# A change to a kernel

A Trainium2 kernel in raw Bass. Each change is traced through the code before it is run; then its result is given, and at the end why.

## The inputs

From the reference program:

~~~python
kernel_name = 'mk_seq_postln_d2_jaxref_r8_50f977'
~~~

The reference program's inputs, by name, type and shape:

~~~text
L0_attn_x: float32 [8, 512, 128]
L0_attn_Wq: float32 [128, 128]
L0_attn_Wm: float32 [128, 128]
L0_attn_W1: float32 [128, 256]
L0_attn_W2: float32 [256, 128]
L0_attn_g1: float32 [128]
L0_attn_b1: float32 [128]
L0_attn_g2: float32 [128]
L0_attn_b2: float32 [128]
L0_ffn_router_w: float32 [64, 128]
L0_ffn_w_gate: float32 [64, 128, 96]
L0_ffn_w_up: float32 [64, 128, 96]
L0_ffn_w_down: float32 [64, 96, 128]
L0_ffn_ws_gate_up: float32 [128, 192]
L0_ffn_ws_down: float32 [96, 128]
L1_attn_ln_w: float32 [128]
L1_attn_ln_b: float32 [128]
L1_attn_Wh: float32 [128, 512]
L1_attn_bh: float32 [512]
L1_attn_Wqk: float32 [128, 128]
L1_attn_bqk: float32 [128]
L1_attn_qk_w: float32 [4, 128]
L1_attn_qk_b: float32 [4, 128]
L1_attn_rel_table: float32 [32]
L1_attn_Wout: float32 [256, 128]
L1_attn_bout: float32 [128]
L1_ffn_Wg: float32 [8, 128]
L1_ffn_W1: float32 [8, 512, 128]
L1_ffn_b1: float32 [8, 512]
L1_ffn_Wo: float32 [128, 256]
L1_ffn_bo: float32 [128]
~~~

## The kernel

This version passes the check below. Parts that the changes do not touch are left out, as marked.

~~~python
import numpy as np
import concourse.bass as bass
from concourse import mybir
from contextlib import ExitStack
F32 = mybir.dt.float32
F32R = mybir.dt.float32r
I32 = mybir.dt.int32
U32 = mybir.dt.uint32
ALU = mybir.AluOpType
ACT = mybir.ActivationFunctionType
AX = mybir.AxisListType
P = 128
B, L, D = 8, 512, 128
T = B * L
NT = L // P
PAIRS = B // 2
EPS = 1e-5
H0, DH = 8, 16
ATTN_EPS = 1e-6
E0, K0N, F0, CAP = 64, 8, 96, 64
EP = E0 // 2
EP_EARLY = 12
AHEAD = 8
ROW = D + E0
NKEY = T * K0N
NEG = -3.0e38
STRUCK = 3.0e38
G, HID, QK = 32, 256, 128
BIAS_SCALE = float(QK) ** 0.5
NBUCKET, MAXDIST = 32, 128
E1, H1 = 8, 256
# ... lines 32 to 39 stand in the diff
def bcast_mid(ap, n):
    return ap.unsqueeze(1).broadcast_to([ap.shape[0], n, ap.shape[1]])
def bucket_runs():
    exact = NBUCKET // 2
    runs = []
    for n in range(G):
        if n < exact:
            b = n
        else:
            b = exact + int(np.float32(np.log(np.float32(n) / np.float32(exact))) / np.float32(np.log(MAXDIST / exact))
                            * np.float32(NBUCKET - exact))
            b = min(b, NBUCKET - 1)
        if runs and runs[-1][2] == b:
            runs[-1] = (runs[-1][0], runs[-1][1] + 1, b)
        else:
# ... lines 55 to 58 left out
class StageA:
    N = B
    N_WEIGHTS = 10
    def __init__(self, sb, sem, where):
        self.b = b = {}
        def k(name, shape, dt=F32):
            b[name] = sb("a_" + name, shape, dt, where=where)
        k("Wq", [P, D]); k("Wm", [P, D]); k("W1", [P, 2 * D]); k("W2", [P, 2, D]); k("rw", [E0, D]); k("rwT", [P, E0])
# ... lines 67 to 69 left out
        k("tri", [P, P]); k("tri_r", [P, P], F32R); k("tok", [1, L]); k("tok_r", [1, L], F32R); k("one", [1, P]); k("one_r", [1, P], F32R)
        k("offs", [P, PAIRS]); k("mhalf", [P, 2 * NT]); k("eps", [P, 2 * NT])
        for u in range(2):
            k(f"x{u}", [P, NT * D]); k(f"r{u}", [P, NT * D]); k(f"xw{u}", [P, NT, ROW]); k(f"ex{u}", [P, NT * E0]); k(f"lg{u}", [P, NT * E0])
# ... lines 74 to 77 left out
        k("top", [P, NT, 8]); k("zap", [P, NT * E0]); k("mask", [P, NT, 2, E0]); k("maskT", [P, L], F32R); k("esum", [P, NT])
        self.s = {n: sem("a_" + n) for n in """weights consts setup_pe setup_act setup_dve
            xT_mm xT_sb q_mm negq eq q_sb feat_sb featT_mm featT_sb kv_mm kvs_sb num_mm z_step msg_sb msgT_mm msgT_sb
            hT_mm m2_mm hT_sb sqm_sb var_m l_mm lg_mlp_mm sql_sb var_l var_eps rstd r_half r_step add st3 mv3 rstd3_step
            x1_sb x1T_mm x1T_kept lgt_mm lg_sb pick d_sb ex_sb mask_sb w_sb maskT_mm maskT_sb rank_mm key_sb""".split()}
# ... lines 83 to 85 left out
    def seq(n):
        return n // 2 + PAIRS * (n % 2)
    def stored(self, eng):
        for u in range(2):
            eng.wait_ge(self.xw_stored[u], 32 * PAIRS)
    def consts(self, pool):
        g, b, s, nc = self.nc.gpsimd, self.b, self.s, self.nc
        c = [0]
        def chain(ins):
            c[0] += 1
            ins.then_inc(s["consts"], 1)
            pool.wait_ge(s["consts"], c[0])
# ... lines 98 to 102 left out
        chain(g.affine_select(out=hm, in_=hm, compare_op=ALU.is_ge, fill=0.0, base=0, pattern=[[-DH, H0], [0, DH]], channel_multiplier=1))
        chain(g.affine_select(out=hm, in_=hm, compare_op=ALU.is_ge, fill=0.0, base=DH - 1, pattern=[[DH, H0], [0, DH]], channel_multiplier=-1))
        chain(g.affine_select(out=hi, in_=hi, compare_op=ALU.is_ge, fill=0.0, base=0, pattern=[[-DH, H0]], channel_multiplier=1))
        chain(g.affine_select(out=hi, in_=hi, compare_op=ALU.is_ge, fill=0.0, base=DH - 1, pattern=[[DH, H0]], channel_multiplier=-1))
# ... lines 107 to 112 left out
        chain(g.affine_select(out=b["tri"][:, :], in_=b["tri"][:, :], compare_op=ALU.is_ge, fill=0.0, base=0, pattern=[[1, P]], channel_multiplier=-1))
        chain(g.memset(b["tri"][0:E0, E0:P], 0.0))
        chain(g.tensor_copy(b["tri_r"][:, :], b["tri"][:, :]))
        g.iota(b["tok"][:, :], pattern=[[-K0N, L]], base=0, channel_multiplier=0, allow_small_or_imprecise_dtypes=True)
        chain(g.memset(b["one"][:, :], 1.0))
        g.tensor_copy(b["tok_r"][:, :], b["tok"][:, :])
        chain(g.tensor_copy(b["one_r"][:, :], b["one"][:, :]))
        for u in range(2):
            ins = g.iota(b["offs"][u * E0:(u + 1) * E0, :], pattern=[[-K0N * L, PAIRS]], base=NKEY + 1 - K0N * L * PAIRS * u, channel_multiplier=0,
# ... lines 122 to 145 left out
    def store(self, sp, n):
        u, at = n % 2, self.seq(n)
# ... lines 148 to 150 left out
        sp.dma_start(self.table_view[at], xw[:, :, :]).then_inc(self.xw_stored[u], 16)
        sp.dma_start(self.base_rows[:, at], xw[:, :, 0:D]).then_inc(self.xw_stored[u], 16)
# ... lines 153 to 188 left out
    def act(self, act):
        a, b, s, bank = self.nc.scalar, self.b, self.s, self.bank
        def setup_transposed():
# ... lines 192 to 194 left out
            a.copy(b["rwT"][:, :], bank[5][:, 0:E0]).then_inc(s["setup_act"], 1)
# ... lines 196 to 204 left out
        for k in range(self.N + 3):
# ... lines 206 to 221 left out
            if 0 <= n < self.N:
                act.wait_ge(s["hT_mm"], 2 * n + 1)
                if n:
                    act.wait_ge(s["lg_mlp_mm"], n)
# ... lines 226 to 262 left out
            if 0 <= n < self.N and n % 2:
                act.wait_ge(s["maskT_mm"], n // 2 + 1)
                if n > 1:
                    act.wait_ge(s["key_sb"], n // 2)
                a.copy(b["maskT"][:, :], bank[1][:, :]).then_inc(s["maskT_sb"], 1)
            n = k - 2
            if 0 <= n < self.N:
                at = self.seq(n)
                act.wait_ge(s["x1T_mm"], n + 1)
                a.copy(self.x1T_all[:, at * L:(at + 1) * L], bank[0][:, :]).then_inc(s["x1T_kept"], 1)
            if k + 1 < self.N:
                copy_xT(k + 1)
            if 0 <= n < self.N:
# ... lines 276 to 278 left out
                a.copy(b[f"lg{n % 2}"][:, :], bank[5][:, 0:NT * E0]).then_inc(s["lg_sb"], 1)
# ... lines 280 to 285 left out
    def dve(self, dve):
        v, b, s, bank, pair = self.nc.vector, self.b, self.s, self.bank, self.pair
        def setup():
            dve.wait_ge(s["weights"], 16 * self.N_WEIGHTS)
            v.tensor_reduce(b["wmu"][:, 0:1], b["Wm"][:, :], AX.X, ALU.add)
            v.tensor_reduce(b["wmu"][:, 1:3], b["W2"][:, :, :], AX.X, ALU.add).then_inc(s["setup_dve"], 1)
# ... lines 292 to 294 left out
            v.tensor_scalar(b["Wmc"][:, :], b["Wm"][:, :], b["wmu"][:, 0:1], None, ALU.subtract)
            for h in range(2):
                ins = v.tensor_scalar(b["W2c"][:, h, :], b["W2"][:, h, :], b["wmu"][:, 1 + h:2 + h], None, ALU.subtract)
# ... lines 298 to 301 left out
        for k in range(self.N + 3):
            n = k
            if n < self.N:
                dve.wait_ge(s["eq"], n + 1)
                if n:
                    dve.wait_ge(s["kv_mm"], n)
                v.scalar_tensor_tensor(out=b["feat"][:, :], in0=bank[2][:, :], scalar=0.0, in1=b["e"][:, :], op0=ALU.max, op1=ALU.add).then_inc(s["feat_sb"], 1)
                if n == 0:
                    setup()
                    dve.wait_ge(s["consts"], self.consts_first)
            n = k - 2
            if 0 <= n < self.N:
                r = b[f"r{n % 2}"]
                dve.wait_ge(s["add"], 2 * n + 2)
                for j in range(NT):
                    ins = v.bn_stats(b["st3"][:, 6 * j:6 * j + 6], r[:, j * D:(j + 1) * D])
                ins.then_inc(s["st3"], 1)
# ... lines 319 to 342 stand in the diff
                if n:
                    dve.wait_ge(s["num_mm"], n)
                v.tensor_tensor(b["kvs"][:, 0:D], bank[7][:, 0:D], b["headmask"][:, 0:D], ALU.mult)
                v.tensor_scalar(b["kvs"][:, D:D + H0], b["headmask"][:, D:D + H0], bank[7][:, D:D + 1], None, ALU.mult).then_inc(s["kvs_sb"], 1)
            if 0 <= m < self.N:
                dve.wait_ge(s["pick"], 5 * m + 2)
# ... lines 349 to 354 stand in the diff
                if n:
                    dve.wait_ge(s["var_eps"], n)
                v.tensor_reduce(b["var"][:, 0:NT], b["sqm"][:, :].rearrange("p (j d) -> p j d", d=D), AX.X, ALU.add).then_inc(s["var_m"], 1)
            if 0 <= m < self.N:
                dve.wait_ge(s["ex_sb"], m + 1)
                dve.wait_ge(s["mask_sb"], m + 1)
                v.tensor_tensor(ex, ex, b["mask"][:, :, m % 2, :], ALU.mult).then_inc(s["pick"], 1)
            if 0 <= n < self.N:
                dve.wait_ge(s["sql_sb"], n + 1)
                v.tensor_reduce(b["var"][:, NT:2 * NT], b["sql"][:, :].rearrange("p (j d) -> p j d", d=D), AX.X, ALU.add).then_inc(s["var_l"], 1)
            if 0 <= m < self.N:
                dve.wait_ge(s["pick"], 5 * m + 3)
                v.tensor_reduce(b["esum"][:, :], ex, AX.X, ALU.add).then_inc(s["pick"], 1)
                dve.wait_ge(s["pick"], 5 * m + 4)
                v.reciprocal(b["esum"][:, :], b["esum"][:, :]).then_inc(s["pick"], 1)
                dve.wait_ge(s["pick"], 5 * m + 5)
                if m >= 2:
                    dve.wait_ge(self.xw_stored[m % 2], 32 * (m // 2))
                v.tensor_tensor(b[f"xw{m % 2}"][:, :, D:ROW], ex, bcast_last(b["esum"][:, :], E0), ALU.mult).then_inc(s["w_sb"], 1)
            n = k
            if n < self.N:
                num = pair[3][:, :, 0:2 * (D + H0)].rearrange("p b (t c) -> p b t c", c=D + H0)
                msg = b["msg"][:, :].rearrange("p (b t c) -> p b t c", b=2, t=2)
                dve.wait_ge(s["num_mm"], n + 1)
                v.tensor_scalar(b["z"][:, :, :, :], num[:, :, :, D:D + H0], ATTN_EPS, None, ALU.add).then_inc(s["z_step"], 1)
                dve.wait_ge(s["z_step"], 2 * n + 1)
                v.reciprocal(b["z"][:, :, :, :], b["z"][:, :, :, :]).then_inc(s["z_step"], 1)
                dve.wait_ge(s["z_step"], 2 * n + 2)
                if n:
                    dve.wait_ge(s["msgT_mm"], n)
                for x in range(2):
# ... lines 386 to 392 stand in the diff
                dve.wait_ge(s["rank_mm"], i + 1)
# ... lines 394 to 400 stand in the diff
                for name, bk, at in (("m", 3, 0), ("l", 4, NT)):
                    if name == "l":
                        dve.wait_ge(s["add"], 2 * n + 1)
                    for j in range(NT):
# ... lines 405 to 410 stand in the diff
            for j in range(NT):
                ins = t.transpose(dst[:, j * P:(j + 1) * P], src(j), ident[:, :])
            return ins
        def tile(name):
            return lambda j: b[name][:, j * D:(j + 1) * D]
        def x_transpose(n):
            self.wait_x(pe, n)
            transposes(bank[1], tile(f"x{n % 2}")).then_inc(s["xT_mm"], 1)
        def setup_transposes():
            pe.wait_ge(s["weights"], 16 * self.N_WEIGHTS)
            t.transpose(bank[4][:, 0:D], b["Wm"][:, :], ident[:, :]).then_inc(s["setup_pe"], 1)
            t.transpose(bank[5][:, 0:E0], b["rw"][:, :], ident[0:E0, 0:E0]).then_inc(s["setup_pe"], 1)
        def setup_fold():
            pe.wait_ge(s["setup_act"], 1)
            t.matmul(bank[4][:, 2 * D:4 * D], b["WmT"][:, :], b["W1"][:, :], start=True, stop=True).then_inc(s["setup_pe"], 1)
        pe.wait_ge(self.ident_ready, 1)
        x_transpose(0)
        for k in range(self.N + 3):
            n = k
            if n < self.N:
# ... lines 431 to 433 left out
                if n >= 5 and n % 2:
                    pe.wait_ge(s["key_sb"], (n - 3) // 2)
# ... lines 436 to 441 left out
            if 0 <= n < self.N:
# ... lines 443 to 446 left out
                if n >= 2:
                    pe.wait_ge(s["lg_sb"], n - 1)
# ... lines 449 to 471 left out
            if 0 <= n < self.N:
# ... lines 473 to 482 left out
                ins.then_inc(s["lg_mlp_mm"], 1)
# ... lines 484 to 513 left out
            if 0 <= n < self.N:
                at = self.seq(n)
# ... lines 516 to 518 left out
                else:
                    pe.wait_ge(s["lg_sb"], n)
                if n == 0:
                    pe.wait_ge(s["setup_act"], 2)
                for j in range(NT):
                    ins = t.matmul(bank[5][:, j * E0:(j + 1) * E0], self.x1T_all[:, at * L + j * P:at * L + (j + 1) * P], b["rwT"][:, :], start=True, stop=True)
                ins.then_inc(s["lgt_mm"], 1)
            n = k
            if n < self.N:
                pe.wait_ge(s["msg_sb"], n + 1)
                if n >= 2:
                    pe.wait_ge(s["x1T_kept"], n - 1)
                transposes(bank[0], tile("msg")).then_inc(s["msgT_mm"], 1)
class StageC:
    def __init__(self, nc, sb, sem):
        self.nc = nc
        keep = {}
        def k(name, shape, dt=F32):
            keep[name] = sb("c_" + name, shape, dt)
        k("rows", [NROWS, D]); k("cols", [P, NROWS]); k("whqk", [P, 2 * HID + QK])
        k("wh_hi", [P, 2 * HID + QK], F32R); k("wh_lo", [P, 2 * HID + QK], F32R)
        k("bias_row", [1, 2 * HID + QK]); k("last", [1, P]); k("shift", [P, P])
        k("quadw", [P, 2]); k("quadb", [P, 2])
# ... lines 542 to 548 stand in the diff
        self.sem = sem
        self.setup_loaded = sem("c_setup_loaded")
        self.setup_skew = sem("c_setup_skew")
        self.setup_pool = sem("c_setup_pool")
        self.act_setup = sem("c_setup_act")
        self.setup_cols = sem("c_setup_cols")
        self.w1_loaded = sem("c_w1_loaded")
        self.n_loads = 18
    def buffers(self, sb):
        b = {}
        def k(name, shape, dt=F32):
            b[name] = sb("c_" + name, shape, dt)
        k("c", [P, NT, K0N * D]); k("y", [P, NT * D])
        k("w1_hi", [P, E1, 2 * H1], F32R); k("w1_lo", [P, E1, 2 * H1], F32R)
        for u in range(2):
# ... lines 564 to 566 left out
            k(f"acc{u}", [P, NT, H1]); k(f"comb{u}", [P, NT * E1]); k(f"csum{u}", [P, NT])
# ... lines 568 to 575 left out
        for n in ("top", "dif", "s1", "s2", "zap"):
            k(n, [P, NT * E1])
# ... lines 578 to 580 left out
        self.s = {n: self.sem("c_" + n) for n in """pad w1_mm w1_hi w1_lo first_sum sum_step y st_r mv_r rz_step z zT_mm zh zl
            v_mm gate_mm x2 sig5 prod5 quads diag_mm t1 t2 atd off_mm off2 av_mm go w_mm y3 st_a mv_a rs_step rf_step rs_a x3
            x3T_mm x3h x3l lg_mm gate_step sig_d u_mm sig g acc accT_mm accT out_mm bo4 y4 st_f mv_f rs_f outb relu ml""".split()}
# ... lines 584 to 608 left out
    def setup_pool_early(self, pool):
        g, k = self.nc.gpsimd, self.k
        c = [0]
        def chain(ins):
            c[0] += 1
            ins.then_inc(self.setup_pool, 1)
            pool.wait_ge(self.setup_pool, c[0])
# ... lines 616 to 618 left out
        ins = g.tensor_scalar(k["ext"][:, G - 1:G - 1 + exact], k["rel"][:, 0:exact], BIAS_SCALE, None, ALU.mult)
# ... lines 620 to 625 left out
        self.pool_masked = c[0]
        chain(g.memset(k["ltmask"][:, :], 0.0))
        for q in range(P // G - 1):
            chain(g.memset(k["ltmask"][q * G:(q + 1) * G, (q + 1) * G:P], 1.0))
        g.memset(k["mhalf"][:, :], -0.5)
        g.memset(k["eps"][:, :], EPS)
        chain(g.memset(k["last"][:, :], 0.0))
        chain(g.memset(k["last"][:, P - 1:P], 1.0))
        chain(g.tensor_copy(k["shift"][:, :], self.ident[:, :]))
        chain(g.affine_select(out=k["shift"][:, 0:P - 1], in_=k["shift"][:, 0:P - 1], compare_op=ALU.not_equal, fill=-1.0, base=1 - P,
                              pattern=[[0, P - 1]], channel_multiplier=1))
        chain(g.tensor_scalar(k["wg8c"][:, :], k["wg8"][:, :], k["wg8"][:, D - 1:D], None, ALU.subtract))
        self.pool_consts = c[0]
        self.pool_chain = chain
        self.pool_c = c
# ... lines 641 to 646 stand in the diff
            ins = g.tensor_tensor(k["w1n"][:, c, 0:D - 1], k["w1n"][:, c, 0:D - 1], bcast_last(k["w127"][:, c], D - 1), ALU.subtract)
        chain(ins)
    def setup_pool_scale(self, pool):
        g, k, chain = self.nc.gpsimd, self.k, self.pool_chain
        cols = k["cols"]
        pool.wait_ge(self.act_setup, 1)
        g.tensor_scalar(k["shift"][:, 0:P - 1], k["shift"][:, 0:P - 1], cols[:, 0:1], None, ALU.mult)
        chain(g.tensor_copy(k["shift"][:, P - 1:P], cols[:, 1:2]))
        self.pool_shift = self.pool_c[0]
        pool.wait_ge(self.act_setup, 2)
        chain(g.tensor_copy(k["wh_hi"][:, :], k["whqk"][:, :]))
        chain(g.tensor_copy(k["w1n"][:, :, D - 1], cols[:, 21:53]))
        self.pool_w1 = self.pool_c[0]
    def setup_pool_late(self, pool):
        g, k, chain = self.nc.gpsimd, self.k, self.pool_chain
        cols = k["cols"]
# ... lines 663 to 670 stand in the diff
        self.pool_done = self.pool_c[0]
    def setup_pe(self, pe):
        t, k, bank = self.nc.tensor, self.k, self.bank
        pe.wait_ge(self.setup_loaded, 16 * self.n_loads)
        pe.wait_ge(self.setup_pool, self.pool_consts)
        t.transpose(bank[3][:, 0:NROWS], k["rows"][:, :], self.ident[0:NROWS, 0:NROWS])
        t.transpose(bank[3][:, 64:64 + E1], k["wg8c"][:, :], self.ident[0:E1, 0:E1])
        for h in range(2):
            ins = t.transpose(bank[3][:, 128 + h * D:128 + (h + 1) * D], k["wo"][:, h * P:(h + 1) * P], self.ident[:, :])
        ins.then_inc(self.setup_cols, 1)
        pe.wait_ge(self.setup_pool, self.pool_shift)
        for dst, c in ((bank[7][:, 0:2 * HID], slice(0, 2 * HID)), (bank[3][:, 384:384 + QK], slice(2 * HID, 2 * HID + QK))):
            t.matmul(dst, k["shift"][:, :], k["whqk"][:, c], start=True, stop=False)
            ins = t.matmul(dst, k["last"][:, :], k["bias_row"][:, c], start=False, stop=True)
        ins.then_inc(self.setup_cols, 1)
    def setup_act(self, act):
# ... lines 687 to 689 left out
        a.copy(k["wgT"][:, :], bank[3][:, 64:64 + E1])
# ... lines 691 to 731 left out
    def pool(self, pool):
        g, b, s, k = self.nc.gpsimd, self.b, self.s, self.k
        def rstd(name, n, step, at, done):
            var = b["mv_" + name][:, :].rearrange("p (j t) -> p j t", t=2)[:, :, 1]
            pool.wait_ge(s["mv_" + name], n)
            g.tensor_tensor(b["rs_" + name][:, :], var, k["eps"][:, :], ALU.add).then_inc(s[step], 1)
            pool.wait_ge(s[step], at)
# ... lines 739 to 752 left out
        def body(pool, ur, ua, r=None, a=None, f=None, t=None):
# ... lines 754 to 778 left out
            if r is not None:
# ... lines 780 to 794 left out
                g.tensor_tensor(x2, y3d, bcast_last(mean, D), ALU.subtract).then_inc(s["rz_step"], 1)
# ... lines 796 to 807 left out
    def act(self, act):
        a_, b, s, k, bank = self.nc.scalar, self.b, self.s, self.k, self.bank
        cols, SIG = k["cols"], ACT.Sigmoid
        X, Y, Z = bank[5], bank[6], bank[7]
# ... lines 812 to 815 left out
        def gate(a, step, src):
            if step >= 2:
                act.wait_ge(s["prod5"], 5 * a + (step - 1))
            a_.activation(b[f"sgt{step % 2}"][:, :], src[:, :], SIG).then_inc(s["sig5"], 1)
# ... lines 820 to 824 left out
        def body(act, ur, ua, r=None, a=None, f=None, t=None):
            uf = ur
            for q in range(2 * E1):
                if f is not None:
                    sig(f, q)
                if a is not None and q == AT["gate"]:
                    act.wait_ge(s["gate_mm"], 3 * a + 1)
                    gate(a, 0, X)
# ... lines 833 to 836 left out
                if a is not None:
                    if q == AT["zT"]:
                        act.wait_ge(s["zT_mm"], a + 1)
                        a_.copy(b["zh"][0:P - 1, :], X[0:P - 1, :]).then_inc(s["zh"], 1)
                    if q == AT["gate"]:
                        act.wait_ge(s["gate_mm"], 3 * a + 2)
                        gate(a, 1, Z)
                    if q == AT["v"]:
                        act.wait_ge(s["v_mm"], 2 * a + 1)
                        gate(a, 3, Z)
# ... lines 847 to 853 left out
                        ins.then_inc(s["quads"], 1)
                    if q == AT["gate2"]:
                        act.wait_ge(s["gate_mm"], 3 * a + 3)
                        gate(a, 2, X)
                    if q == AT["sim"]:
                        act.wait_ge(s["off_mm"], 2 * a + 1)
                        a_.copy(b["off1"][:, :], Z[:, :])
                        act.wait_ge(s["t1"], a + 1)
                        a_.activation(b["rl"][:, :, :], b["t"][:, :, :], ACT.Relu).then_inc(s["relu"], 1)
                        act.wait_ge(s["relu"], a + 1)
                        a_.activation(b["rl"][:, :, :], b["rl"][:, :, :], ACT.Square).then_inc(s["t2"], 1)
                    if q == AT["off"]:
                        act.wait_ge(s["off_mm"], 2 * a + 2)
                        a_.copy(b["off2"][:, :], X[:, 0:256]).then_inc(s["off2"], 1)
                    if q == AT["x3T"]:
# ... lines 869 to 875 stand in the diff
                    act.wait_ge(s["rz_step"], 9 * r + 5)
                    for j in range(NT):
                        c = slice(j * D, (j + 1) * D)
                        ins = a_.activation(b[f"z{ur}"][:, c], b["y"][:, c], ACT.Identity, scale=b["rq"][:, j:j + 1], bias=b["nm"][:, j:j + 1])
                    ins.then_inc(s["z"], 1)
        self.bodies(act, body)
    def dve(self, dve):
        v, b, s, k, bank = self.nc.vector, self.b, self.s, self.k, self.bank
        cols = k["cols"]
        X, Y, Z = bank[5], bank[6], bank[7]
        def stats(name, src, n):
            st = b["st_" + name][:, :].rearrange("p (j t) -> p j t", t=6)
            mv = b["mv_" + name][:, :].rearrange("p (j t) -> p j t", t=2)
            for j in range(NT):
                ins = v.bn_stats(st[:, j, :], src[:, j * D:(j + 1) * D])
            ins.then_inc(s["st_" + name], 1)
            dve.wait_ge(s["st_" + name], n)
            v.memset(self.landing(), 0.0)
# ... lines 894 to 897 left out
        def w1_low(q):
            dve.wait_ge(s["w1_hi"], q + 1)
            v.tensor_tensor(b["w1_lo"][:, q, :], bank[q % 4][:, :], b["w1_hi"][:, q, :].bitcast(F32), ALU.subtract).then_inc(s["w1_lo"], 1)
# ... lines 901 to 916 left out
        v.memset(self.landing(), 0.0)
# ... lines 918 to 920 left out
        for u in range(2):
            v.memset(self.landing(), 0.0).then_inc(self.out_stored[u], 16)
        dve.wait_ge(self.setup_pool, self.pool_done)
        dve.wait_ge(s["pad"], 2)
        def norm(name, dst, src, rs, done):
            mv = b["mv_" + name][:, :].rearrange("p (j t) -> p j t", t=2)
            for j in range(NT):
                ins = v.tensor_scalar(dst[:, j * D:(j + 1) * D], src[:, j * D:(j + 1) * D], mv[:, j, 0:1], rs[:, j:j + 1], ALU.subtract, ALU.mult)
            if done is not None:
                ins.then_inc(done, 1)
        def prod(a, step, src, dst):
            dve.wait_ge(s["sig5"], 5 * a + (step + 1))
            v.tensor_tensor(dst, src[:, :], b[f"sgt{step % 2}"][:, :], ALU.mult).then_inc(s["prod5"], 1)
        def unit(f, uf, q):
# ... lines 935 to 938 left out
            if jj == 0 and e == 1 and not first(f):
                dve.wait_ge(s["acc"], 7 * f)
            dst = b[f"acc{uf}"] if e == 0 else b[f"g{e % 2}"]
            for x in range(2):
                j = 2 * jj + x
                ins = v.scalar_tensor_tensor(out=dst[:, j, :], in0=self.pair[q % 2][:, x, 0:H1], scalar=b[f"comb{uf}"][:, j * E1 + e:j * E1 + e + 1],
                                             in1=b[f"sg{q % 2}"][:, x, :], op0=ALU.mult, op1=ALU.mult)
            ins.then_inc(s["g"], 1)
        def gating(a, ua, step):
            def t3(ap):
                return ap.rearrange("p (j e) -> p j e", e=E1)
            n = NT * E1
            lg, inv, mask, em, zsum = (Z[:, n * i:n * i + n] for i in range(5))
            top, s1 = t3(b["top"][:, :]), t3(b["s1"][:, :])
# ... lines 953 to 986 stand in the diff
            uf = ur
            for q in range(2 * E1):
                if f is not None:
                    if q == 0:
                        dve.wait_ge(s["gate_step"], GATE_STEPS * f + GATE_STEPS)
                    unit(f, uf, q)
                if a is not None and q == AT["x3"]:
                    dve.wait_ge(s["rs_a"], a + 1)
                    norm("a", b[f"x3{ua}"], X, b["rs_a"], s["x3"])
                if t is not None:
                    if q == AT["y4"]:
                        csum, T = b[f"csum{ua}"], bank[4]
                        v.tensor_reduce(csum[:, :], b[f"comb{ua}"][:, :].rearrange("p (j e) -> p j e", e=E1), AX.X, ALU.add).then_inc(s["bo4"], 1)
                        dve.wait_ge(s["bo4"], 3 * t + 1)
                        dve.wait_ge(s["out_mm"], t + 1)
                        v.memset(self.landing(), 0.0)
# ... lines 1003 to 1009 left out
                        v.memset(self.landing(), 0.0)
# ... lines 1011 to 1015 left out
                if a is not None:
                    if q == AT["zT"]:
                        dve.wait_ge(s["zh"], a + 1)
                        v.tensor_tensor(b["zl"][0:P - 1, :], X[0:P - 1, :], b["zh"][0:P - 1, :].bitcast(F32), ALU.subtract).then_inc(s["zl"], 1)
                    if q == AT["gate"]:
                        prod(a, 0, X, b["gateT"][:, 0, :])
                        prod(a, 1, Z, b["qkT"][:, :])
                    if q == AT["v"]:
                        prod(a, 3, Z, b["v"][:, 2:4, :].rearrange("p j e -> p (j e)"))
                        prod(a, 4, Y, b["v"][:, 0:2, :].rearrange("p j e -> p (j e)"))
                    if q == AT["gate2"]:
                        prod(a, 2, X, b["gateT"][:, 1, :])
                    if q == AT["sim"]:
                        dve.wait_ge(s["diag_mm"], a + 1)
                        t_, ml = b["t"][:, :, :], Y[:, :].rearrange("p (j i) -> p j i", i=P)
                        v.tensor_tensor(t_, X[:, :].rearrange("p (j i) -> p j i", i=P), bcast_mid(k["biasT"][:, :], NT), ALU.add).then_inc(s["t1"], 1)
# ... lines 1032 to 1037 left out
                    if q == AT["av"]:
                        for h, src in ((0, Y), (1, Z)):
                            dve.wait_ge(s["av_mm"], 2 * a + (h + 1))
                            v.tensor_tensor(b["goT"][:, h, :], src[:, :], b["gateT"][:, h, :], ALU.mult).then_inc(s["go"], 1)
                    if q == AT["w"]:
                        dve.wait_ge(s["x2"], a + 1)
                        dve.wait_ge(s["w_mm"], a + 1)
                        v.tensor_tensor(X[:, :], b[f"x2{ua}"][:, :], X[:, :], ALU.add).then_inc(s["y3"], 1)
                        dve.wait_ge(s["y3"], a + 1)
                        v.memset(self.landing(), 0.0)
                        stats("a", X, a + 1)
                    if q == AT["x3T"]:
                        dve.wait_ge(s["x3h"], a + 1)
                        v.tensor_tensor(b[f"x3l{ua}"][0:P - 1, :], Y[0:P - 1, :], b[f"x3h{ua}"][0:P - 1, :].bitcast(F32), ALU.subtract).then_inc(s["x3l"], 1)
                    for step in GATING.get(q, ()):
                        gating(a, ua, step)
                if r is not None and q == AT["y"] and not first(r):
                    dve.wait_ge(s["y"], r + 1)
                    v.memset(self.landing(), 0.0)
                    stats("r", b["y"], r + 1)
        self.bodies(dve, body)
    def pe(self, pe):
        t, b, s, k, bank = self.nc.tensor, self.b, self.s, self.k, self.bank
        X, Y, Z = bank[5], bank[6], bank[7]
        ident = self.ident
        def split3(dst, w_hi, w_lo, x_hi, x_lo, start=True, stop=True):
            t.matmul(dst, w_hi, x_hi, start=start, stop=False)
            t.matmul(dst, w_hi, x_lo, start=False, stop=False)
            return t.matmul(dst, w_lo, x_hi, start=False, stop=stop)
# ... lines 1067 to 1075 left out
        def up(f, uf, q):
# ... lines 1077 to 1081 left out
            for x in range(2):
                j = 2 * jj + x
                tok = slice(j * P, (j + 1) * P)
                ins = split3(self.pair[q % 2][:, x, :], b[f"x3h{uf}"][:, tok], b[f"x3l{uf}"][:, tok], b["w1_hi"][:, e, :], b["w1_lo"][:, e, :])
            ins.then_inc(s["u_mm"], 1)
        def body(pe, ur, ua, r=None, a=None, f=None, t=None):
# ... lines 1088 to 1091 left out
            for q in range(2 * E1):
                if f is not None:
                    up(f, uf, q)
                if a is not None and q == AT["zT"]:
                    pe.wait_ge(s["z"], a + 1)
                    for j in range(NT):
                        ins = t.transpose(X[:, j * P:(j + 1) * P], b[f"z{ua}"][:, j * D:(j + 1) * D], ident[:, :])
                    ins.then_inc(s["zT_mm"], 1)
                if a is not None and q == AT["gate"]:
                    pe.wait_ge(s["zl"], a + 1)
                    split3(X[:, :], hi[:, HID:HID + P], lo[:, HID:HID + P], zh[:, :], zl[:, :]).then_inc(s["gate_mm"], 1)
                if a is not None and q == AT["gate"]:
                    if not first(a):
                        pe.wait_ge(s["gate_step"], GATE_STEPS * a)
                    split3(Z[:, :], hi[:, 2 * HID:], lo[:, 2 * HID:], zh[:, :], zl[:, :]).then_inc(s["gate_mm"], 1)
# ... lines 1107 to 1123 left out
                if a is not None:
                    if q == AT["v"]:
                        pe.wait_ge(s["prod5"], 5 * a + 2)
                        for j in (2, 3, 0, 1):
                            dst = (Y, Z)[j // 2][:, (j % 2) * HID:(j % 2 + 1) * HID]
                            tok = slice(j * P, (j + 1) * P)
                            ins = split3(dst, zh[:, tok], zl[:, tok], hi[:, 0:HID], lo[:, 0:HID])
                            if j % 2:
                                ins.then_inc(s["v_mm"], 1)
                    if q == AT["gate2"]:
                        pe.wait_ge(s["prod5"], 5 * a + 1)
                        split3(X[:, :], hi[:, HID + P:2 * HID], lo[:, HID + P:2 * HID], zh[:, :], zl[:, :]).then_inc(s["gate_mm"], 1)
                    if q == AT["sim"]:
                        pe.wait_ge(s["quads"], a + 1)
                        pe.wait_ge(s["prod5"], 5 * a + 5)
                        for j in range(NT):
                            tok = slice(j * P, (j + 1) * P)
                            t.matmul(X[:, tok], b["qk"][:, tok], b["qq"][:, tok], start=True, stop=True)
                            ins = t.matmul(Y[:, tok], b["lk"][:, tok], b["lq"][:, tok], start=True, stop=True)
                        ins.then_inc(s["diag_mm"], 1)
                        t.matmul(Z[:, 0:384], b["lk"][:, 0:P], b["lq"][:, P:L], start=True, stop=True)
                        t.matmul(Z[:, 384:512], b["lk"][:, 2 * P:3 * P], b["lq"][:, 3 * P:L], start=True, stop=True).then_inc(s["off_mm"], 1)
                    if q == AT["off"]:
                        pe.wait_ge(s["t1"], a + 1)
                        t.matmul(X[:, 0:256], b["lk"][:, P:2 * P], b["lq"][:, 2 * P:L], start=True, stop=True).then_inc(s["off_mm"], 1)
                    if q == AT["av"]:
                        pe.wait_ge(s["atd"], a + 1)
                        pe.wait_ge(s["off2"], a + 1)
                        for h, dst in ((0, Y), (1, Z)):
                            c = slice(h * P, (h + 1) * P)
                            t.matmul(dst[:, P:L], b["v"][:, 0, c], b["off1"][:, 0:384], start=True, stop=False, skip_group_check=True)
                            t.matmul(dst[:, 0:P], b["v"][:, 0, c], b["t"][:, 0, :], start=False, stop=False, skip_group_check=True)
                            t.matmul(dst[:, 2 * P:L], b["v"][:, 1, c], b["off2"][:, 0:256], start=False, stop=False, skip_group_check=True)
                            t.matmul(dst[:, 3 * P:L], b["v"][:, 2, c], b["off1"][:, 384:512], start=False, stop=False, skip_group_check=True)
                            for j in range(1, NT):
                                ins = t.matmul(dst[:, j * P:(j + 1) * P], b["v"][:, j, c], b["t"][:, j, :], start=False, stop=(j == NT - 1), skip_group_check=True)
                            ins.then_inc(s["av_mm"], 1)
                    if q == AT["w"]:
                        pe.wait_ge(s["go"], 2 * a + 2)
                        for j in range(NT):
                            for h in range(2):
                                ins = t.matmul(X[:, j * D:(j + 1) * D], b["goT"][:, h, j * P:(j + 1) * P], k["wout"][:, h, :], start=(h == 0), stop=(h == 1))
                        ins.then_inc(s["w_mm"], 1)
                    if q == AT["x3T"]:
                        pe.wait_ge(s["x3"], a + 1)
                        for j in range(NT):
                            ins = t.transpose(Y[:, j * P:(j + 1) * P], b[f"x3{ua}"][:, j * D:(j + 1) * D], ident[:, :])
                        ins.then_inc(s["x3T_mm"], 1)
                    if q == AT["lg"]:
                        pe.wait_ge(s["x3l"], a + 1)
# ... lines 1174 to 1180 stand in the diff
          ln_w, ln_b, Wh, bh, Wqk, bqk, qk_w, qk_b, rel_table, Wout, bout, Wg, W1e, b1e, Wo, bo, out):
    ctx = ExitStack()
    with ctx:
        def scope():
            return ExitStack()
        def sb(name, shape, dt=F32, where=ctx):
            return where.enter_context(nc.sbuf_tensor(name, shape, dt))
        def sem(name):
            return ctx.enter_context(nc.semaphore(name))
        table = nc.dram_tensor("token_rows", (T + 1, ROW), F32, kind="Internal").ap()
        contrib = nc.dram_tensor("routed_rows", (NKEY, D), F32, kind="Internal").ap()
        ident = sb("ident", [P, P])
        base_all = sb("base_all", [P, B, NT * D])
        landing_all = sb("landing", [P, 96])
        cells = iter(range(96))
        def landing():
            c = next(cells)
            return landing_all[:, c:c + 1]
        C = StageC(nc, sb, sem)
# ... lines 1200 to 1207 left out
        both = sb("both", [E0, 2 * CAP], where=AB)
        slot_key = sb("slot_key", [E0, CAP], where=AB)
# ... lines 1210 to 1218 left out
        A = scope()
        SA = StageA(sb, sem, A)
# ... lines 1221 to 1226 left out
        C.buffers(sb)
# ... lines 1228 to 1272 left out
            if m >= 2:
                pe.wait_ge(s_["y_sb"], m - 1)
            for h in range(2):
                ins = nc.tensor.matmul(bank[4 + m % 2][h * CAP:(h + 1) * CAP, 0:D], hexp[m % 2][:, h * CAP:(h + 1) * CAP], wd[:, h, :],
                                       start=True, stop=True)
            ins.then_inc(s_["y_mm"], 1)
        C.pair = pair
        C.bank, C.ident, C.landing, C.base_all = bank, ident, landing, base_all
        C.rows_scattered, C.y_sb, C.base_sb = s_["rows_scattered"], s_["y_sb"], s_["base_sb"]
        C.first_part = [(sem_, 16 + at) for sem_, at in ((SA.x_loaded[0], 16 * (B // 2 + 1)), (SA.x_loaded[1], 16 * (B // 2)),
                                                         (SA.xw_stored[0], 32 * PAIRS), (SA.xw_stored[1], 32 * PAIRS))]
        C.skew = nc.dram_tensor("bias_rows", (G, 2 * G - 1), F32, kind="Internal").ap()
        C.contrib_view = contrib.rearrange("(b j p k) d -> b p j (k d)", j=NT, p=P, k=K0N)
        C.out_view = out.rearrange("b (j p) d -> b p j d", p=P)
        C.inputs = dict(Wq=Wq, ln_w=ln_w, ln_b=ln_b, Wh=Wh, bh=bh, Wqk=Wqk, bqk=bqk, qk_w=qk_w, qk_b=qk_b, rel_table=rel_table,
# ... lines 1288 to 1293 stand in the diff
        block = ctx.enter_context(nc.Block())
        @block.gpsimd
        def _(pool):
            g = nc.gpsimd
            count = [0]
            def chain(ins):
                count[0] += 1
                ins.then_inc(s_["pool_setup"], 1)
                pool.wait_ge(s_["pool_setup"], count[0])
            chain(g.memset(ident[:, :], 0.0))
            g.affine_select(out=ident[:, :], in_=ident[:, :], compare_op=ALU.not_equal, fill=1.0, base=0,
                            pattern=[[-1, P]], channel_multiplier=1).then_inc(s_["ident_ready"], 1)
            g.memset(zeros, 0.0).then_inc(s_["zero_tile"], 1)
            SA.consts(pool)
            SA.pool(pool, lambda: C.setup_pool_early(pool))
# ... lines 1309 to 1315 left out
            C.setup_pool_w1(pool)
            C.setup_pool_scale(pool)
            SA.stored(pool)
            shared_product(1, 0)
            with pool.Fori(0, PAIRS - 1) as i:
# ... lines 1321 to 1327 left out
            C.setup_pool_late(pool)
            pool.wait_ge(s_["slot_index"], 2)
            pool.wait_ge(SA.s["x1T_kept"], B)
# ... lines 1331 to 1346 left out
            C.pool(pool)
        @block.sync
        def _(sp):
            SA.sync_weights(sp, dict(Wm=Wm, W1=W1, Wq=Wq, router_w=router_w, W2=W2, g1=g1, g2=g2, b1=b1, b2=b2,
                                     shared=[(wsgu_sb[:, :], ws_gate_up), (wsd_sb[:, :], ws_down)]))
            C.setup_sync(sp)
# ... lines 1353 to 1360 left out
            def early_down():
                sp.dma_start(wd_e[:, :, :], w_down[0:2 * EP_EARLY].rearrange("e p f -> p e f")).then_inc(s_["early_weights"], 16)
                sp.dma_start(C.k["w1n"][:, :, :], W1e.rearrange("e (c p) d -> p (e c) d", p=P)).then_inc(C.w1_loaded, 16)
            for n in range(B + 3):
                if n + 2 < B:
                    SA.load(sp, n + 2)
# ... lines 1367 to 1370 left out
                if n == 2:
                    C.setup_sync_skew(sp)
                if n >= 3:
                    SA.store(sp, n - 3)
                if 1 <= n <= NZ:
                    zero(slice(n - 1, n))
            SA.stored(sp)
            sp.wait_ge(SA.s["key_sb"], PAIRS)
# ... lines 1379 to 1385 left out
            C.sync(sp)
        @block.scalar
        def _(act):
            a = nc.scalar
            SA.act(act)
            C.setup_act(act)
# ... lines 1392 to 1400 left out
            with act.Fori(0, PAIRS - 1) as i:
# ... lines 1402 to 1414 left out
            C.act(act)
        @block.vector
        def _(dve):
            v = nc.vector
            SA.dve(dve)
            rounds = [0]
            def step(ins):
# ... lines 1422 to 1424 left out
            dve.wait_ge(SA.s["key_sb"], PAIRS)
            for r in range(CAP // 8):
                step(v.max(cand[:, 8 * r:8 * r + 8], keyT[:, :]))
                if r < CAP // 8 - 1:
                    step(v.match_replace(keyT[:, :], cand[:, 8 * r:8 * r + 8], keyT[:, :], 0.0))
            v.tensor_copy(both[:, 0:CAP], cand[0:E0, :])
            step(v.tensor_copy(both[:, CAP:2 * CAP], cand[E0:2 * E0, :]))
            for r in range(CAP // 8):
                step(v.max(slot_key[:, 8 * r:8 * r + 8], both[:, :]))
                if r < CAP // 8 - 1:
                    step(v.match_replace(both[:, :], slot_key[:, 8 * r:8 * r + 8], both[:, :], 0.0))
            v.tensor_scalar(slot_key[:, :], slot_key[:, :], -1.0, float(NKEY), ALU.mult, ALU.add).then_inc(s_["slots_sb"], 1)
            dve.wait_ge(s_["slotT_mm"], 1)
            pairs = bank[6][0:CAP, 0:E0].rearrange("c (m two) -> c m two", two=2)
# ... lines 1439 to 1450 left out
            C.dve(dve)
        @block.tensor
        def _(pe):
            t = nc.tensor
            SA.pe(pe)
            C.setup_pe(pe)
            pe.wait_ge(SA.s["key_sb"], PAIRS)
# ... lines 1458 to 1466 left out
            pe.wait_ge(SA.s["x1T_kept"], B)
            shared_up(0, 0)
            with pe.Fori(0, PAIRS - 1) as i:
# ... lines 1470 to 1478 left out
            t.transpose(bank[6][0:CAP, 0:E0], slot_key[:, :], ident[0:E0, 0:E0]).then_inc(s_["slotT_mm"], 1)
# ... lines 1480 to 1490 left out
            C.pe(pe)
# ... lines 1492 to 1509 left out
~~~

## The check

Each version is built for the chip and then run in the instruction-level simulator with its race detector on. The run must end, and the outputs must be finite and agree with the reference within bounds. A version can fail by a data race, a semaphore race, a deadlock, NaN or inf, wrong values, a read of memory that it has not written, or a refusal by the build. The simulator fills memory that was never written with NaN and refuses most reads of bytes that still belong to an earlier tile.

## Change 1, to the kernel above

~~~diff
--- before.py
+++ after.py
@@ -32,8 +32,8 @@
 MASKED = -1e30
 NROWS = 5 + 4 + 4 + E1 + 4 * E1
 AT = dict(zT=0, accT=1, out=3, gate=2, y4=4, quads=3, gate2=3, v=4, outb=6, sim=6, off=7, atd=7, av=8, w=9, x3=10, x3T=12, lg=13, y=7, z=11)
-GATING = {13: (1, 2, 3, 4), 14: (5, 6, 7, 8), 15: (9, 10, 11)}
-GATE_STEPS = 11
+GATING = {13: (1, 2, 3, 4, 5), 14: (6, 7, 8, 9), 15: (10, 11, 12)}
+GATE_STEPS = 12
 def bcast_last(ap, n):
     shape = list(ap.shape) + [n]
     return ap.unsqueeze(len(shape) - 1).broadcast_to(shape)
@@ -319,24 +319,40 @@
             m = k - 3
             if 0 <= m < self.N:
                 lg, ex = b[f"lg{m % 2}"][:, :].rearrange("p (j e) -> p j e", e=E0), b[f"ex{m % 2}"][:, :].rearrange("p (j e) -> p j e", e=E0)
-                dve.wait_ge(s["lg_sb"], m + 1)
-                for j in range(NT):
-                    ins = v.max(b["top"][:, j, :], lg[:, j, :])
-                ins.then_inc(s["pick"], 1)
-            if 0 <= n < self.N:
+                zap = b["zap"][:, :].rearrange("p (j e) -> p j e", e=E0)
+            def aggregate():
                 dve.wait_ge(s["st3"], n + 1)
                 if n:
                     dve.wait_ge(s["rstd3_step"], 4 * n)
                 for j in range(NT):
                     ins = v.bn_aggr(b["mv3"][:, 2 * j:2 * j + 2], b["st3"][:, 6 * j:6 * j + 6])
                 ins.then_inc(s["mv3"], 1)
-            if 0 <= m < self.N:
-                dve.wait_ge(s["pick"], 5 * m + 1)
+            def pick_top():
+                dve.wait_ge(s["lg_sb"], m + 1)
+                for j in range(NT):
+                    ins = v.max(b["top"][:, j, :], lg[:, j, :])
+                ins.then_inc(s["pick"], 1)
+            def from_top():
                 v.tensor_tensor(ex, lg, bcast_last(b["top"][:, :, 0], E0), ALU.subtract).then_inc(s["d_sb"], 1)
-                zap = b["zap"][:, :].rearrange("p (j e) -> p j e", e=E0)
+            def strike():
                 for j in range(NT):
                     ins = v.match_replace(zap[:, j, :], b["top"][:, j, :], lg[:, j, :], NEG)
                 ins.then_inc(s["pick"], 1)
+            if k < self.N:
+                if 0 <= m < self.N:
+                    pick_top()
+                if 0 <= n < self.N:
+                    aggregate()
+            else:
+                if 0 <= n < self.N:
+                    aggregate()
+                if 0 <= m < self.N:
+                    pick_top()
+            if 0 <= m < self.N:
+                dve.wait_ge(s["pick"], 5 * m + 1)
+                if m < self.N - 1:
+                    from_top()
+                strike()
             n = k
             if n < self.N:
                 dve.wait_ge(s["kv_mm"], n + 1)
@@ -349,6 +365,8 @@
                 if m > 1:
                     dve.wait_ge(s["maskT_mm"], m // 2)
                 v.tensor_tensor(b["mask"][:, :, m % 2, :], zap, lg, ALU.not_equal).then_inc(s["mask_sb"], 1)
+                if m == self.N - 1:
+                    from_top()
             n = k - 1
             if 0 <= n < self.N:
                 dve.wait_ge(s["sqm_sb"], n + 1)
@@ -386,7 +404,7 @@
                     ins = v.tensor_tensor(msg[:, x].rearrange("p t (h c) -> p t h c", c=DH), num[:, x, :, 0:D].rearrange("p t (h c) -> p t h c", c=DH),
                                           bcast_last(b["z"][:, x], DH), ALU.mult)
                 ins.then_inc(s["msg_sb"], 1)
-            if 0 <= m < self.N and m % 2:
+            def write_keys():
                 i = m // 2
                 if i == 0:
                     dve.wait_ge(s["consts"], self.consts_all)
@@ -394,7 +412,7 @@
                 v.scalar_tensor_tensor(out=self.keyT[:, i * L:(i + 1) * L], in0=bank[2][:, :], scalar=b["offs"][:, i:i + 1],
                                        in1=b["maskT"][:, :].bitcast(F32), op0=ALU.add, op1=ALU.mult).then_inc(s["key_sb"], 1)
             n = k - 1
-            if 0 <= n < self.N:
+            def add_norms():
                 r = b[f"r{n % 2}"]
                 dve.wait_ge(s["rstd"], n + 1)
                 dve.wait_ge(s["r_step"], n + 1)
@@ -405,6 +423,12 @@
                         c = slice(j * D, (j + 1) * D)
                         ins = v.scalar_tensor_tensor(out=r[:, c], in0=bank[bk][:, c], scalar=b["rstd"][:, at + j:at + j + 1], in1=r[:, c], op0=ALU.mult, op1=ALU.add)
                     ins.then_inc(s["add"], 1)
+            if k < self.N and 0 <= m and m % 2:
+                write_keys()
+            if 0 <= n < self.N:
+                add_norms()
+            if k >= self.N and m < self.N and m % 2:
+                write_keys()
     def pe(self, pe):
         t, b, s, bank, pair, ident = self.nc.tensor, self.b, self.s, self.bank, self.pair, self.ident
         def transposes(dst, src):
@@ -542,7 +566,7 @@
         k("biasT", [P, P]); k("ltmask", [P, P]); k("rel", [1, 64]); k("ext", [1, 64])
         k("wout", [P, 2, D]); k("wo", [P, H1]); k("woT", [P, 2, D])
         k("bout_bc", [P, D]); k("bo_bc", [P, D]); k("wg8", [E1, D]); k("wg8c", [E1, D]); k("wgT", [P, E1])
-        k("wg_hi", [P, E1], F32R); k("wg_lo", [P, E1], F32R)
+        k("wg_hl", [P, 2 * E1], F32R)
         k("w1n", [P, 4 * E1, D]); k("w127", [P, 4 * E1])
         k("mhalf", [P, NT]); k("eps", [P, NT])
         self.k = keep
@@ -641,6 +665,7 @@
     def setup_pool_w1(self, pool):
         g, k, chain = self.nc.gpsimd, self.k, self.pool_chain
         pool.wait_ge(self.w1_loaded, 16)
+        pool.wait_ge(self.keys_written, PAIRS)
         chain(g.tensor_copy(k["w127"][:, :], k["w1n"][:, :, D - 1]))
         for q in range(4):
             c = slice(8 * q, 8 * q + 8)
@@ -663,8 +688,8 @@
         chain(g.tensor_tensor(k["wh_lo"][:, :], k["whqk"][:, :], k["wh_hi"][:, :].bitcast(F32), ALU.subtract))
         g.tensor_scalar(k["quadw"][:, :], cols[:, 5:7], 1.0 / G, None, ALU.mult)
         g.tensor_scalar(k["quadb"][:, :], cols[:, 9:11], 1.0 / G, None, ALU.mult)
-        chain(g.tensor_copy(k["wg_hi"][:, :], k["wgT"][:, :]))
-        chain(g.tensor_tensor(k["wg_lo"][:, :], k["wgT"][:, :], k["wg_hi"][:, :].bitcast(F32), ALU.subtract))
+        chain(g.tensor_copy(k["wg_hl"][:, 0:E1], k["wgT"][:, :]))
+        chain(g.tensor_tensor(k["wg_hl"][:, E1:], k["wgT"][:, :], k["wg_hl"][:, 0:E1].bitcast(F32), ALU.subtract))
         pool.wait_ge(self.setup_skew, 16 * (1 + P // G))
         chain(g.affine_select(out=k["biasT"][:, :], in_=k["biasT"][:, :], compare_op=ALU.is_ge, fill=MASKED, base=0,
                               pattern=[[1, P]], channel_multiplier=-1))
@@ -869,7 +894,7 @@
                         act.wait_ge(s["x3T_mm"], a + 1)
                         a_.copy(b[f"x3h{ua}"][0:P - 1, :], Y[0:P - 1, :]).then_inc(s["x3h"], 1)
                     if q == AT["lg"]:
-                        act.wait_ge(s["gate_step"], GATE_STEPS * a + 2)
+                        act.wait_ge(s["gate_step"], GATE_STEPS * a + 3)
                         a_.activation(b["s1"][:, :], b["dif"][:, :], SIG)
                         a_.activation(b["s2"][:, :], b["dif"][:, :], SIG, scale=-1.0).then_inc(s["sig_d"], 1)
                 if r is not None and q == AT["z"]:
@@ -953,34 +978,38 @@
             if step == 1:
                 dve.wait_ge(s["lg_mm"], a + 1)
                 v.memset(self.landing(), 0.0)
-                for j in range(NT):
-                    ins = v.max(top[:, j, :], t3(lg)[:, j, :])
+                halves = Z[:, 256:256 + 2 * n].rearrange("p (j h e) -> p j h e", h=2, e=E1)
+                ins = v.tensor_tensor(t3(lg), halves[:, :, 0, :], halves[:, :, 1, :], ALU.add)
             else:
                 dve.wait_ge(s["gate_step"], GATE_STEPS * a + (step - 1))
             if step == 2:
+                v.memset(self.landing(), 0.0)
+                for j in range(NT):
+                    ins = v.max(top[:, j, :], t3(lg)[:, j, :])
+            elif step == 3:
                 ins = v.tensor_tensor(t3(b["dif"][:, :]), t3(lg), bcast_last(top[:, :, 0], E1), ALU.subtract)
-            elif step == 3:
+            elif step == 4:
                 ins = v.memset(top[:, :, 2:E1], STRUCK)
-            elif step == 4:
+            elif step == 5:
                 v.memset(self.landing(), 0.0)
                 for j in range(NT):
                     ins = v.match_replace(t3(b["zap"][:, :])[:, j, :], top[:, j, :], t3(lg)[:, j, :], NEG)
-            elif step == 5:
+            elif step == 6:
                 v.tensor_tensor(mask, b["zap"][:, :], lg, ALU.not_equal)
                 dve.wait_ge(s["sig_d"], a + 1)
                 ins = v.reciprocal(inv, b["s2"][:, :])
-            elif step == 6:
+            elif step == 7:
                 ins = v.tensor_tensor(b["s1"][:, :], b["s1"][:, :], inv, ALU.mult)
-            elif step == 7:
+            elif step == 8:
                 v.tensor_reduce(zsum[:, 0:NT], s1, AX.X, ALU.add)
                 ins = v.tensor_tensor(em, b["s1"][:, :], mask, ALU.mult)
-            elif step == 8:
+            elif step == 9:
                 ins = v.tensor_reduce(b["esum"][:, :], t3(em), AX.X, ALU.add)
-            elif step == 9:
+            elif step == 10:
                 ins = v.scalar_tensor_tensor(out=b["den"][:, :], in0=zsum[:, 0:NT], scalar=1e-9, in1=b["esum"][:, :], op0=ALU.mult, op1=ALU.add)
-            elif step == 10:
+            elif step == 11:
                 ins = v.reciprocal(b["den"][:, :], b["den"][:, :])
-            elif step == 11:
+            elif step == 12:
                 ins = v.tensor_tensor(t3(b[f"comb{ua}"][:, :]), t3(em), bcast_last(b["den"][:, :], E1), ALU.mult)
             ins.then_inc(s["gate_step"], 1)
         def body(dve, ur, ua, r=None, a=None, f=None, t=None):
@@ -1174,7 +1203,9 @@
                         xh, xl = b[f"x3h{ua}"], b[f"x3l{ua}"]
                         for j in range(NT):
                             tok = slice(j * P, (j + 1) * P)
-                            ins = split3(Z[:, j * E1:(j + 1) * E1], xh[:, tok], xl[:, tok], k["wg_hi"][:, :], k["wg_lo"][:, :])
+                            at = 256 + j * 2 * E1
+                            t.matmul(Z[:, at:at + 2 * E1], xh[:, tok], k["wg_hl"][:, :], start=True, stop=False, skip_group_check=True)
+                            ins = t.matmul(Z[:, at:at + E1], xl[:, tok], k["wg_hl"][:, 0:E1], start=False, stop=True, skip_group_check=True)
                         ins.then_inc(s["lg_mm"], 1)
         self.bodies(pe, body)
 def build(nc, x_in, Wq, Wm, W1, W2, g1, b1, g2, b2, router_w, w_gate, w_up, w_down, ws_gate_up, ws_down,
@@ -1288,6 +1319,7 @@
                         Wout=Wout, bout=bout, Wg=Wg, W1e=W1e, b1e=b1e, Wo=Wo, bo=bo)
         SA.nc, SA.bank, SA.pair, SA.ident, SA.ident_ready = nc, bank, pair, ident, s_["ident_ready"]
         SA.x1T_all, SA.keyT = x1T_all, keyT
+        C.keys_written = SA.s["key_sb"]
         SA.x_view = x_in.rearrange("b (j p) d -> b p j d", p=P)
         SA.table_view = table[0:T, :].rearrange("(b j p) r -> b p j r", j=NT, p=P)
         SA.base_rows = base_all[:, :, :].rearrange("p b (j d) -> p b j d", d=D)
~~~

### Trace

1. The hunks in order.
- GATING gets 12 steps and GATE_STEPS becomes 12.
- Stage A DVE: aggregate and pick_top swap for k >= 8, and from_top moves behind the mask when m == 7. These touch top, ex, zap, mv3, pick, d_sb.
- write_keys and add_norms become closures and swap for k >= 8. They touch banks 2, 3, 4, r, keyT, key_sb, add.
- wg_hi and wg_lo merge into wg_hl [P, 16].
- Pool gains a wait on key_sb >= 4 before w127.
- Pool fills both halves of wg_hl.
- ACT waits for gate_step 12a+3.
- Gating has a new step 1, and the later steps shift by one.
- PE router logits go to Z columns 256:320.
- C.keys_written is bound in build.

2. Do the closures see the right n and m? aggregate is called while n = k-2, before `n = k`. add_norms is called after `n = k - 1`. write_keys uses only m. At k=4, m=1 gives i=0 and write_keys still runs first; at k=8, m=5 gives i=2 and it runs after add_norms(7). lg, ex and zap are bound under the same 0 <= m < N that guards their calls. Each binding is correct.

3. Can aggregate ahead of pick_top stall? At k=8, n=6 and m=5. aggregate waits for st3 >= 7, which DVE has just incremented, and rstd3_step >= 24, the steps of tiles 0 to 5. The logits of tile 5 come from x1 of tile 5, which needs those same steps, so the old order already implied them. At k=10, n=8 and aggregate is skipped. The order is satisfiable.

4. Does the late from_top at m=7 lose an order or form a cycle? DVE waits for pick >= 36, strikes (pick 37), waits for pick >= 37 and maskT_mm >= 3, writes the mask, then writes ex with d_sb 8. maskT_mm 3 is for pair 2 at k=8 and needs mask_sb of tile 5, not d_sb 8. top was completed by the pick 36 wait, and neither match_replace nor the mask writes top or lg. The multiply of ex waits for ex_sb >= 8, so ACT has finished with ex. The ACT lines between are left out, but the printed maskT copy waits for maskT_mm 4, which comes from mask_sb 8, now earlier than d_sb. No cycle shows.

5. Can write_keys behind add_norms hang at k=8? add_norms(7) waits for rstd 8, r_step 8 and later add 15, which it increments itself. Printed waits on key_sb are PE `(n - 3) // 2`, at most 2, and ACT `n // 2`, which is 2 at m=5 and 3 at m=7. The value 3 is needed only at k=10, after DVE has finished k=8. For bank 2, the next rank matmul needs maskT_sb 4, whose copy waited for key_sb 3, so the read of bank 2 is over. It closes on `act.wait_ge(s["key_sb"], n // 2)`.

6. Is Pool's `pool.wait_ge(self.keys_written, PAIRS)` reachable? keys_written is assigned before the Block. The wait follows SA.pool on Pool, and key_sb 4 needs the stage A streams, among them PE rank, ACT maskT and DVE. The value is never lowered in the printed lines. The wait only delays Pool.

7. wg_hl: who writes it? Pool writes [:, 0:8] from wgT in a chained copy, then [:, 8:16] from wgT minus the first half after that chain's wait. Both come before pool_done, under the new name, on all 128 partitions. One [P, 16] F32R tile replaces two [P, 8] tiles, so the payload per partition is unchanged at 64 bytes.

8. PE logits. j=0 writes Z[256:272] with start, then adds xl*hi into 256:264; j=3 ends at 320. By the Trainium skill's PSUM page, a start clears bits over the whole bank and leaves data. Each j's second matmul follows its own start directly, so its bits are set and it adds; the clear by j=1 harms no finished data. Columns 0:8 hold xh*hi + xl*hi and columns 8:16 hold xh*lo, whose sum equals the old split3. The open stop on columns 8:16 resembles the `av` groups, which also carry skip_group_check. Z's last reader before this is the goT product, which precedes w, x3 and x3T. The gating temporaries use 0:160 and do not overlap.

9. Gating counts. Step 3 writes dif and brings the count to 12a+3, matching ACT's wait. Step 6 waits for sig_d before the reciprocal. Step 12 writes comb, matching `GATE_STEPS * f + GATE_STEPS`. GATING lists 5+4+3 = 12 steps. PE's reuse of Z waits for 12a. Step 2 reads lg after waiting for 12a+1. All agree.

10. Is the new step 1 legal for its engine? `v.tensor_tensor(t3(lg), halves[:, :, 0, :], halves[:, :, 1, :], ALU.add)`: halves is a view of Z[:, 256:320] and Z is bank[7], PSUM. So both tensor inputs lie in PSUM. The shapes are [128, 4, 8] each and the output is fp32 PSUM, which is fine. The Trainium skill's PSUM page allows a VectorE instruction at most one tensor input from PSUM; with two, the second reads as zeros without an error. Neither input is a pointer scalar, so the exception does not cover it. Elsewhere the printed tensor_tensor calls pair PSUM with SBUF: `num` with z, X with x2, em with den, zap with lg. This operand pair breaks the rule on every trip.

11. How would it show? A builder that enforces the operand rule refuses the kernel before any run. If it does not, the chip's rule drops xh*lo, leaving finite logits of lower precision that may alter close top-2 choices. A simulator that reads both inputs would give correct sums. Which of these the builder and simulator do is not settled by the printed lines.

12. Weighing: the stage A reorderings, the Pool wait, the wg_hl split and the step counts all close. The one fault is the two-PSUM-input add in gating step 1. A build refusal would be met first, wrong values next. The forecast is a refusal by the build, with a real chance that the simulator accepts the add.

Verdict before the run: the build refuses it (chance of passing: 27 in 100).

### Result

The version was refused by the build.

~~~text
AssertionError: tensor_tensor: in0 and in1 cannot both be in PSUM; an instruction reads at most one non-scalar input from PSUM (copy one to SBUF first)
  line 1087, in dve: self.bodies(dve, body)
  line 723, in bodies: body(eng, 1, 0, r=1, a=0)
  line 1082, in body: gating(a, ua, step)
  line 982, in gating: ins = v.tensor_tensor(t3(lg), halves[:, :, 0, :], halves[:, :, 1, :], ALU.add)
~~~

## Trying a fix

Step 10 of the trace found this fault: the refused line 982 is the add in gating step 1, whose `in0` and `in1` are both views of `Z`, which is `bank[7]` in PSUM. A repair can sum the halves through one PSUM input. The other printed gating steps pair PSUM with SBUF.

~~~diff
--- before.py
+++ after.py
@@ -979,6 +979,6 @@
                 dve.wait_ge(s["lg_mm"], a + 1)
                 v.memset(self.landing(), 0.0)
-                halves = Z[:, 256:256 + 2 * n].rearrange("p (j h e) -> p j h e", h=2, e=E1)
-                ins = v.tensor_tensor(t3(lg), halves[:, :, 0, :], halves[:, :, 1, :], ALU.add)
+                halves = Z[:, 256:256 + 2 * n].rearrange("p (j h e) -> p j e h", h=2, e=E1)
+                ins = v.tensor_reduce(t3(lg), halves, AX.X, ALU.add)
             else:
                 dve.wait_ge(s["gate_step"], GATE_STEPS * a + (step - 1))
~~~

The reduction takes one PSUM input, puts `h` innermost and adds exactly the two halves of each logit, so `lg` at columns 0:32 gets the intended sum and `gate_step` still counts 12. Input columns 256:320 and output do not overlap. The risks are the builder's view of a four-dimensional reduction, one more `landing` cell per gating, and a stage A fault in left-out lines that the refusal hid. A pass is likely. Chance of passing: 84 in 100.

The patched version failed with a data race.

~~~text
PsumBankConflict: PSUM bank conflict (core 0): DVE READ(pair2) and the earlier PE WRITE(pair2) both use PSUM bank 4, partitions 0-31, and nothing orders them: the earlier instruction is PE instruction #463 and engine DVE is only synchronized with PE instructions through #455. Two engines may not access one 2048-byte PSUM bank within the same 32-partition quadrant at the same time, reads included and whether or not their bytes overlap (here partitions 0-127 on PE and 0-127 on DVE): the bank is one single-ported RAM per partition and the hardware does not arbitrate. On trn2 the NEFF runs to completion and NRT reports TRAINIUM_NC_ERROR_TYPE_PSUM_COLLISION (NRT_EXEC_COMPLETED_WITH_ERR, code 1004), a colliding read can return corrupted data and a colliding Activation or DVE write is mostly dropped; measured for every pairing of a PE write, an Activation read or write and a DVE read or write in one block, clean across quadrants and across banks. Order the two with a semaphore wait, or put them on different banks. (neuron-cc's scheduler fences such pairs, in a pass concourse does not run; T
~~~

### A second try, on top of the first

The refusal is gone: the reduction builds, and a second fault that it hid now shows. DVE reads bank 4 while PE write #463 is unordered with it; DVE knows PE only through #455. The message's tail is cut. The printed bank 4 read in stage A is the `l` pass of `add_norms`. Its `rstd` wait likely reaches back to `l_mm` only, and the eight writes after #455 likely are the left-out matmuls ending in `lg_mlp_mm`. For k < 8 the `num_mm` wait n + 1 covers them. At k = 8 there is none; before the change `write_keys` ran first, and its `rank_mm` 3 wait ordered them. Moving it behind `add_norms` lost that. A repair must order the `l` read itself; a wait on `lg_mlp_mm` keeps the swap.

~~~diff
--- before.py
+++ after.py
@@ -420,4 +420,5 @@
                     if name == "l":
                         dve.wait_ge(s["add"], 2 * n + 1)
+                        dve.wait_ge(s["lg_mlp_mm"], n + 1)
                     for j in range(NT):
                         c = slice(j * D, (j + 1) * D)
~~~

The printed ACT wait for `lg_mlp_mm` n before tile n fits one increment per tile, so n + 1 names tile n's own writes. All increments come from PE in order, so later ones do not race with the wait. A cycle would need those matmuls to wait, directly or through another engine, for something that DVE gives only after this wait, such as `add` of the same tile, which the former order makes unlikely. Left-out lines and another hidden fault in stage C remain the risk; a pass is likelier. Chance of passing: 80 in 100.

The patched version passed the check.

The run confirms both patches in the simulator; the patched version was not run on a chip. They cure both faults and keep the swap. The second cause guessed at left-out PE lines; the pass shows the wait on `lg_mlp_mm` supplies enough order, not which matmuls collided. The wait also stands for the earlier tiles, where the try took the order to be given already by the `num_mm` wait, which rests on left-out PE lines too. The first try is too broad where it says that the other printed gating steps "pair PSUM with SBUF": several of them, such as the `memset` and the reductions, take one tensor input or none; none takes two from PSUM. No other printed place calls for mending.

## Why change 1 failed

Two rules decide the case. A VectorE `tensor_tensor` may take at most one non-scalar input from PSUM: the builder states it, and so does the Trainium skill's page on PSUM. Before the change, `split3` summed all products in matmul accumulation, so no VectorE add of PSUM halves existed.

The same page says that two engines may not use one bank and quadrant at the same time, and the hardware does not arbitrate. The other wait of the `l` pass, on `add`, counts DVE's own increments and so orders nothing against PE. What protected the read for the last tile was a wait made for another purpose, the one on `rank_mm` in the key write ahead of it. Moving a block also moves the order that its waits gave to the code behind it.

On a chip. The build refuses this version, so no program exists and nothing reaches a chip.

The trace in hindsight. Step 10 decided the refusal: it placed both inputs in `bank[7]` and applied the one-PSUM-input limit. The result settles the doubt of step 11: the builder enforces the rule. Wrong values were not run.

Step 10 is too broad where it says that elsewhere the printed tensor_tensor calls "pair PSUM with SBUF": some, such as stage A's `ex` from `lg` and `top`, read SBUF alone, which the limit allows as well.

Step 5 asked whether `write_keys` behind `add_norms` could hang and whether its read of bank 2 was over in time. It did not ask which order `add_norms` lost when the wait on `rank_mm` no longer came first. It is also false where it says "Printed waits on key_sb are PE `(n - 3) // 2`, at most 2, and ACT". Printed waits for `PAIRS`, which is 4, also stand in the sync, vector and tensor streams after stage A, and Pool gains one. They do not upset its conclusion about a hang.

Step 12 is false where it says that the stage A reorderings all close and that the add is "The one fault". The first try removed the refusal, and the run then met the bank conflict.

The patched version keeps the merged `wg_hl` and the 12 gating steps, which supports steps 7 to 9 in the simulator. Its pass also bears out in the simulator that nothing stalls in steps 3 to 6, which rested partly on left-out lines.

To carry over. When a change moves a sum of partial results out of matmul accumulation into a VectorE `tensor_tensor`, trace each input view back to its bank and check that at most one non-scalar input lies in PSUM. When it also moves a block that contains a wait, list the later accesses that this wait ordered, and give each its own wait if nothing else covers it.
